# A change to a kernel

A Trainium2 kernel in raw Bass. Each change is traced through the code before it is run; then its result is given, and at the end why.

## The inputs

From the reference program:

~~~python
kernel_name = 'mk_gnn_preln_d2_gnn_r8_c2b661'
~~~

The reference program's inputs, by name, type and shape:

~~~text
x: float32 [6250, 256]
src: int32 [106250]
dst: int32 [106250]
edge_type_16: int32 [106250]
L0_gnn_W_w: float32 [256, 256]
L0_gnn_W_b: float32 [256]
L0_gnn_a: float32 [256]
L1_gnn_W_r: float32 [16, 256, 256]
L1_gnn_W0_w: float32 [256, 256]
L1_gnn_W0_b: float32 [256]
~~~

## The kernel

This version passes the check below. Parts that the changes do not touch are left out, as marked.

~~~python
from contextlib import ExitStack
import numpy as np
import concourse.bass as bass
from concourse import mybir
F32 = mybir.dt.float32
BF16 = mybir.dt.bfloat16
I32 = mybir.dt.int32
ALU = mybir.AluOpType
ACT = mybir.ActivationFunctionType
AX = mybir.AxisListType
P = 128
NODES, DIM, HEADS, HD, RELS, EDGES = 6250, 256, 2, 128, 16, 106250
TILES = -(-NODES // P)
# ... lines 14 to 17 left out
CCOL = 50
CHUNKS = ECOL // CCOL
SORTS = 2
ALLC = SORTS * CHUNKS
GRAN = 8
GCOLS = -(-(EPART * CCOL + TILES * (GRAN - 1)) // (P * GRAN))
HI = GCOLS * GRAN
SUB = 4
GROUP = SUB * P
GPG = GROUP // GRAN
UNROLL = 4
MAXGRAN = (EDGES + CHUNKS * TILES * (GRAN - 1)) // GRAN
GROUPS = (MAXGRAN + TILES * (GPG - 1)) // GPG
GROUPS = -(-GROUPS // UNROLL) * UNROLL
REGION = GROUPS * GPG + CHUNKS * GCOLS * P
PADLOC = 1000.0
BIG = float(2.0 ** 100)
SLOPE = 0.2
EPS = 1e-5
TW = 260
HW = HD + 1
TCOL = 2 * HW
class Step:
    def __init__(self, v, least, rnd):
        self.v, self.least, self.round = v, least, rnd
    def slot(self, ring):
        return self.least % ring
    def past(self, n):
        return self.least >= n
def repeat(eng, n, unroll, stages):
    lags = [lag for lag, _ in stages]
    first = -(-(max(lags) + unroll) // unroll) * unroll
    rounds = max(0, (n - first) // unroll)
    def static(j):
        for lag, fn in stages:
            if 0 <= j - lag < n:
                fn(Step(j - lag, j - lag, (j - lag) // unroll))
    for j in range(first):
        static(j)
    if rounds:
        with eng.Fori(0, rounds) as it:
            for u in range(unroll):
                for lag, fn in stages:
                    base = first + u - lag
                    fn(Step(it * unroll + base, base, it + base // unroll))
    for j in range(first + rounds * unroll, n + max(lags)):
        static(j)
def build(nc, A, out):
    ctx = ExitStack()
    with ctx:
        def sb(name, shape, dt=F32):
            return ctx.enter_context(nc.sbuf_tensor(name, shape, dt))
        def sem(name):
            return ctx.enter_context(nc.semaphore(name))
        wh_table = nc.dram_tensor("wh_table", [TILES * P, TW], F32, kind="Internal").ap()
        rel_table = nc.dram_tensor("rel_table", [TILES * P * RELS, DIM], F32, kind="Internal").ap()
        records = nc.dram_tensor("records", [SORTS * REGION, GRAN], F32, kind="Internal").ap()
        gtile_dram = nc.dram_tensor("gtile_dram", [SORTS, 3 * P], I32, kind="Internal").ap()
        X = sb("X", [P, TILES, DIM])
# ... lines 77 to 82 stand in the diff
        rstd = sb("rstd", [P, TILES])
        nbias = sb("nbias", [P, TILES])
        eps = sb("eps", [P, 1])
# ... lines 86 to 92 stand in the diff
        class Carve:
            def __init__(self, at=0):
                self.at = at
            def __call__(self, shape, dt=F32):
                n = int(np.prod(shape))
                w = n if dt in (F32, I32) else -(-n // 2)
                v = arena[:, self.at:self.at + w]
# ... lines 100 to 108 left out
        def psum(stack, name, shape, dt=F32):
            return stack.enter_context(nc.psum_tensor(name, shape, dt))
        carve = Carve()
        tile_hot = [carve([TILES, CCOL], BF16) for _ in range(2)]
        rank = [carve([TILES, CCOL]) for _ in range(2)]
        lo_hot = [carve([CCOL, P]) for _ in range(1)]
        hi_val = [carve([CCOL, HI]) for _ in range(1)]
        scan_keep = carve([TILES, CCOL], BF16)
        edge_tile = carve([SORTS, ECOL])
# ... lines 118 to 123 stand in the diff
        hbuf = [sb(f"hbuf{i}", [P, DIM]) for i in range(2)]
        hT = [sb(f"hT{i}", [P, 2, P]) for i in range(2)]
        proj = [sb(f"proj{i}", [P, TW + 2]) for i in range(2)]
        stats = sb("stats", [P, TILES, 6])
        Wx = sbe("Wx", [P, 2, TW + 2])
        abc = sbe("abc", [P, 2 * HD])
        w_in = sbe("w_in", [P, 2, DIM])
# ... lines 131 to 134 left out
        iota_i = sbe("iota_i", [P, P], I32)
        totals = [sbe(f"totals{i}", [P, TILES], BF16) for i in range(2)]
        gran_i = [sbe(f"gran_i{i}", [P, 2, TILES], I32) for i in range(2)]
        gran_f = [sbe(f"gran_f{i}", [P, 2, TILES]) for i in range(2)]
        pos_f = [sbe(f"pos_f{i}", [P, CCOL]) for i in range(2)]
        pos_i = [sbe(f"pos_i{i}", [P, 4, CCOL], I32) for i in range(2)]
        gran_n = sbe("gran_n", [P, TILES, ALLC])
# ... lines 142 to 148 stand in the diff
            pB = [psum(ps, f"pB{i}", [P, 512]) for i in range(2)]
            pC = [psum(ps, f"pC{i}", [P, 512]) for i in range(2)]
            edges_in, weights_in, x_in, zeroed = sem("edges_in"), sem("weights_in"), sem("x_in"), sem("zeroed")
            pool_c, consts, dve_c = sem("pool_c"), sem("consts"), sem("dve_c")
            x_padded, stats_done, std_done, ln_ready = (sem("x_padded"), sem("stats_done"), sem("std_done"), sem("ln_ready"))
            w_ready = sem("w_ready")
            h_ready, hT_ps, hT_ready, proj_ps, proj_ready = (sem("h_ready"), sem("hT_ps"), sem("hT_ready"),
                                                             sem("proj_ps"), sem("proj_ready"))
            proj_out = [sem(f"proj_out{i}") for i in range(2)]
            st_a = sem("st_a")
            sort_a, sort_c, sort_d = sem("sort_a"), sem("sort_c"), sem("sort_d")
            counted, ranked_in, hots, compact, packed_ready = (sem("counted"), sem("totals_ready"), sem("hots"),
                                                               sem("compact"), sem("packed_ready"))
            with nc.Block() as block:
                @block.sync
                def _(sp):
                    for n, name in enumerate(("src", "dst", "edge_type_16")):
                        sp.dma_start(edge_i[0:EPART, n, :], A[name].rearrange("(p c) -> p c", c=ECOL)).then_inc(edges_in, 16)
                    sp.wait_ge(x_padded, 1)
                    sp.dma_start(X[:, 0:FULL, :], A["x"][0:FULL * P, :].rearrange("(t p) d -> p t d", p=P)).then_inc(x_in, 16)
                    sp.dma_start(X[0:REST, FULL, :], A["x"][FULL * P:NODES, :]).then_inc(x_in, 16)
                    sp.dma_start(w_in[:, :, :], A["L0_gnn_W_w"].rearrange("(k p) n -> p k n", p=P)).then_inc(weights_in, 16)
                    sp.dma_start(abc[:, :], A["L0_gnn_a"].rearrange("(o n) -> o n", o=1).to_broadcast([P, 2 * HD])).then_inc(weights_in, 16)
                    sp.dma_start(b_in[:, :], A["L0_gnn_W_b"].rearrange("(o n) -> o n", o=1)).then_inc(weights_in, 16)
                    sp.wait_ge(x_padded, 2)
                    for s in range(SORTS):
                        rows = records[s * REGION:s * REGION + GROUPS * GPG, :].rearrange("(g r) w -> g (r w)", r=GPG)
                        for g in range(0, GROUPS, P):
                            m = min(P, GROUPS - g)
                            sp.dma_start(rows[g:g + m, :], zero[0:m, :]).then_inc(zeroed, 16)
                    def store(k):
                        sp.wait_ge(proj_ready, k.v + 1)
                        sp.dma_start(wh_table.rearrange("(t p) c -> t p c", p=P)[bass.ds(k.v, 1), :, :].rearrange("t p c -> p (t c)"),
                                     proj[k.slot(2)][:, 0:TW]).then_inc(proj_out[k.slot(2)], 16)
# ... lines 183 to 185 left out
                    sp.wait_ge(zeroed, 16 * SORTS * -(-GROUPS // P))
                @block.gpsimd
                def _(g):
                    g.iota(iota_i[:, :], pattern=[[1, P]], base=0, channel_multiplier=0).then_inc(pool_c, 1)
                    g.memset(ident[:, :], 0.0).then_inc(pool_c, 1)
# ... lines 191 to 197 left out
                def _(act):
                    act.wait_ge(stats_done, TILES)
                    act.activation(rstd[:, :], mv[:, :, 1], ACT.Sqrt, bias=eps[:, 0:1]).then_inc(std_done, 1)
                    act.wait_ge(ln_ready, 1)
                    def norm(k):
                        if k.past(2):
                            act.wait_ge(hT_ps, k.v - 1)
                        act.activation(hbuf[k.slot(2)][:, :], X[:, bass.ds(k.v, 1), :].rearrange("p t d -> p (t d)"), ACT.Relu,
                                       bias=nbias[:, bass.ds(k.v, 1)], scale=rstd[:, bass.ds(k.v, 1)]).then_inc(h_ready, 1)
# ... lines 207 to 211 left out
                    def move_proj(k):
                        act.wait_ge(proj_ps, k.v + 1)
                        if k.past(2):
                            act.wait_ge(proj_out[k.slot(2)], k.round * 16)
                        act.activation(proj[k.slot(2)][:, 0:TW], pP[k.slot(2)][:, 0:TW], ACT.Copy)
                        act.activation(SM[:, bass.ds(k.v, 1), 0:2].rearrange("p t c -> p (t c)"), pP[k.slot(2)][:, TW:TW + 2], ACT.Copy).then_inc(proj_ready, 1)
# ... lines 218 to 223 left out
                def layernorm_stats(v):
                    def one(k):
                        v.bn_stats(stats[:, bass.ds(k.v, 1), :].rearrange("p t c -> p (t c)"),
                                   X[:, bass.ds(k.v, 1), :].rearrange("p t d -> p (t d)")).then_inc(st_a, 1)
# ... lines 228 to 234 left out
                    v.scalar_tensor_tensor(nbias[:, :], mv[:, :, 0], -1.0, rstd[:, :], ALU.mult, ALU.mult).then_inc(ln_ready, 1)
                @block.vector
                def _(v):
                    n = [0]
                    def chain(ins):
                        n[0] += 1
# ... lines 241 to 247 stand in the diff
                    v.memset(one_row[:, :], 1.0)
                    v.memset(SM[:, :, 2:4], -BIG)
                    v.memset(scan_keep[:, :, :], 1.0)
                    v.memset(edge_tile[:, :, :], -1.0)
                    v.memset(edge_val[:, :, :], 0.0)
                    v.memset(Wx[:, :, :], 0.0)
                    chain(v.memset(row1[:, :], 0.0))
                    v.memset(scan_keep[:, :, 0:1], 0.0)
                    v.memset(row1[:, HD:HD + 1], 1.0)
                    v.memset(row1[:, HW + HD:HW + HD + 1], 1.0)
# ... lines 258 to 263 stand in the diff
                    chain(v.tensor_single_scalar(ints[E, 1, :], edge_i[E, 0, :], 127, ALU.bitwise_and))
                    v.tensor_copy(edge_tile[E, 0, :], ints[E, 0, :])
                    chain(v.scalar_tensor_tensor(edge_val[E, 0, :], edge_i[E, 1, :], float(P), ints[E, 1, :], ALU.mult, ALU.add))
                    chain(v.tensor_scalar(edge_val[E, 0, :], edge_val[E, 0, :], 1.0, None, ALU.add))
                    v.scalar_tensor_tensor(edge_val[E, 1, :], edge_i[E, 0, :], float(RELS), edge_i[E, 2, :], ALU.mult, ALU.add)
                    v.tensor_single_scalar(ints[E, 0, :], edge_i[E, 1, :], 7, ALU.arith_shift_right)
# ... lines 270 to 274 left out
                    for k in range(3):
                        w_rows, w_to = (w_in[:, k, :], Wx[:, k, :]) if k < 2 else (b_in[0:1, :], row1[0:1, :])
                        q = slice(0, P if k < 2 else 1)
                        for h in range(HEADS):
                            v.tensor_copy(w_to[:, h * HW:h * HW + HD], w_rows[:, h * HD:(h + 1) * HD])
                            for c, a in ((TCOL + h, HD), (TW + h, 0)):
                                chain(v.tensor_tensor_reduce(out=prod[q, :], in0=w_rows[:, h * HD:(h + 1) * HD], in1=abc[q, a:a + HD],
                                                             scale=1.0, scalar=0.0, op0=ALU.mult, op1=ALU.add,
# ... lines 283 to 286 left out
                    def count(k):
# ... lines 288 to 292 left out
                        v.tensor_tensor(tile_hot[sl], keys[:, None, :].to_broadcast([P, TILES, CCOL]),
                                        iota[:, 0:TILES, None].to_broadcast([P, TILES, CCOL]), ALU.is_equal).then_inc(sort_a, 1)
                        v.wait_ge(sort_a, 2 * k.v + 1)
                        v.tensor_tensor_scan(rank[sl].rearrange("p b t -> p (b t)"), scan_keep.rearrange("p b t -> p (b t)"),
                                             tile_hot[sl].rearrange("p b t -> p (b t)"), 0.0, ALU.mult, ALU.add).then_inc(sort_a, 1)
                        v.wait_ge(sort_a, 2 * k.v + 2)
                        v.tensor_copy(totals[sl][:, :], rank[sl][:, :, CCOL - 1]).then_inc(ranked_in, 1)
                    def place(k):
# ... lines 301 to 332 left out
                        v.tensor_tensor(hi_val[0], iota[:, None, 0:HI].to_broadcast([P, CCOL, HI]),
                                        pi[:, 3, :, None].to_broadcast([P, CCOL, HI]), ALU.is_equal).then_inc(sort_d, 1)
# ... lines 335 to 340 left out
                def _(pe):
                    pe.wait_ge(w_ready, 1)
                    def transpose_h(k):
# ... lines 344 to 346 left out
                        for j in range(2):
                            last = pe.transpose(pT[k.slot(2)][:, j, :], hbuf[k.slot(2)][:, j * P:(j + 1) * P], ident[:, :])
# ... lines 349 to 364 left out
                    def compaction(k):
# ... lines 366 to 368 left out
                        for t in range(CCOL):
                            last = pe.matmul(pC[k.slot(2)][:, 0:HI], lo_hot[0][:, t, :], hi_val[0][:, t, :], start=(t == 0), stop=(t == CCOL - 1))
                        last.then_inc(compact, 1)
                    repeat(pe, ALLC, 2, [(0, count), (1, compaction)])
        carve = Carve()
        after = carve([TILES, ALLC])
# ... lines 375 to 391 left out
        with ExitStack() as ps:
# ... lines 393 to 398 left out
            with nc.Block() as block:
                @block.gpsimd
                def _(g):
                    g.iota(gid_i, pattern=[[P, GCOLS]], base=0, channel_multiplier=1).then_inc(p2p, 1)
                    g.iota(group_i, pattern=[[P, 3]], base=0, channel_multiplier=1).then_inc(p2p, 1)
                    for s in range(SORTS):
                        g.iota(unused_i[:, s * CHUNKS:(s + 1) * CHUNKS], pattern=[[GCOLS * P, CHUNKS]],
                               base=s * REGION + GROUPS * GPG, channel_multiplier=0).then_inc(p2p, 1)
# ... lines 407 to 417 left out
                def _(act):
                    act.wait_ge(dest_ready, 1)
                    def stage(k):
                        sl = k.slot(2)
                        if k.past(2):
                            act.wait_ge(scattered[sl], k.round * (16 * GCOLS))
# ... lines 424 to 427 left out
                def _(sp):
# ... lines 429 to 432 left out
                    sp.wait_ge(gt_out, 16 * SORTS)
                    sp.dma_start(gtile[0:1, :, :], gtile_dram[:, 0:GROUPS].rearrange("(o s) g -> o s g", o=1)).then_inc(gt_in, 16)
                    sp.wait_ge(gt_in, 16)
                @block.vector
                def _(v):
# ... lines 438 to 472 left out
                    for s in range(SORTS):
                        cs = slice(s * CHUNKS, (s + 1) * CHUNKS)
                        full = [P, CHUNKS, GCOLS, TILES + 1]
                        chain(v.tensor_tensor(ge, gid[:, None, :, None].to_broadcast(full), gran_at[:, cs, None, :].to_broadcast(full), ALU.is_ge))
                        chain(v.tensor_tensor(ge, ge, delta[:, cs, None, :].to_broadcast(full), ALU.mult))
                        chain(v.tensor_reduce(dest[:, cs, :], ge, AX.X, ALU.add))
                    v.tensor_tensor(dest_i, dest, gid[:, None, :].to_broadcast([P, ALLC, GCOLS]), ALU.add).then_inc(dest_ready, 1)
# ... lines 480 to 485 stand in the diff
        QG = -(-GROUPS // P)
        rec_in = carve([SORTS, QG, GROUP])
        pk = carve([SORTS, GROUPS, SUB])
        nul = carve([GROUPS * SUB])
        qi = carve([GROUPS * SUB], I32)
        loc_i = carve([GROUPS * SUB], I32)
        rel_i = carve([GROUPS * SUB], I32)
# ... lines 493 to 495 left out
        with ExitStack() as ps:
            pR = [psum(ps, f"pR{i}", [P, SUB, P]) for i in range(2)]
            pD = [psum(ps, f"pD{i}", [P, 512]) for i in range(2)]
            rec_ld, rec_ps, rec_mv, p3, deg_hot, deg_ps, deg_add = (sem("rec_ld"), sem("rec_ps"), sem("rec_mv"), sem("p3"), sem("deg_hot"),
                                                                    sem("deg_ps"), sem("deg_add"))
            blocks = [(s, q) for s in range(SORTS) for q in range(QG)]
            with nc.Block() as block:
# ... lines 503 to 509 left out
                def _(pe):
                    pe.wait_ge(rec_ld, 16 * len(blocks))
                    for n, (s, q) in enumerate(blocks):
# ... lines 513 to 516 left out
                        for j in range(SUB):
                            last = pe.transpose(pR[n % 2][:, j, 0:m], view[:, j, :], ident[0:m, 0:m])
                        last.then_inc(rec_ps, 1)
                    def count(k):
# ... lines 521 to 523 left out
                        for c in range(SUB):
                            last = pe.matmul(pD[k.slot(2)][:, 0:RELS], node_hot[k.slot(2)][:, c, :], rel_hot[k.slot(2)][:, c, :],
                                             start=(c == 0), stop=(c == SUB - 1))
                        last.then_inc(deg_ps, 1)
                    repeat(pe, GROUPS, UNROLL, [(0, count)])
                @block.vector
                def _(v):
# ... lines 531 to 541 left out
                    for s in range(SORTS):
                        val = pk[:, s, :, :].rearrange("p g j -> p (g j)")
                        loc = slot_loc[s][:, :, :].rearrange("p g j -> p (g j)")
                        row = slot_idx[s][:, :, :].rearrange("p g j -> p (g j)")
                        v.tensor_scalar(nul, val, 0.0, PADLOC, ALU.is_equal, ALU.mult)
                        chain(v.tensor_scalar(qi, val, -1.0, 0.0, ALU.add, ALU.max))
# ... lines 548 to 553 stand in the diff
                        sl = k.slot(2)
                        if k.past(2):
                            v.wait_ge(deg_ps, k.v - 1)
                        for c in range(SUB):
                            v.tensor_scalar(node_hot[sl][:, c, :], iota[:, :], slot_loc[1][:, bass.ds(k.v, 1), c], None, ALU.is_equal)
                        v.tensor_tensor(rel_hot[sl], iota[:, None, 0:RELS].to_broadcast([P, SUB, RELS]),
                                        slot_rel[:, bass.ds(k.v, 1), :].rearrange("p g j -> p (g j)")[:, :, None].to_broadcast([P, SUB, RELS]), ALU.is_equal).then_inc(deg_hot, 1)
# ... lines 561 to 563 left out
                        if k.past(1):
                            v.wait_ge(deg_add, k.v)
                        d = deg[:, bass.ds(b, 1), :].rearrange("p t r -> p (t r)")
                        v.tensor_tensor(d, d, pD[k.slot(2)][:, 0:RELS], ALU.add).then_inc(deg_add, 1)
                    repeat(v, GROUPS, UNROLL, [(0, hot), (1, add)])
# ... lines 569 to 756 stand in the diff
            pH = [psum(ps, f"qH{i}", [P, 512]) for i in range(UNROLL)]
            w_ld, own_ready, d_c, x_c, x2_done, st2, st2_done, std2, ln2 = (sem(x) for x in (
                "w_ld", "own_ready", "d_c", "x_c", "x2_done", "st2", "st2_done", "std2", "ln2"))
            own_in = [sem(f"own_in{i}") for i in range(2)]
            own_used = sem("own_used")
            h2_ready, h2T_ps, h2T_ready, root_ps, root_add, rel_ps, w0_ps, w0_ready = (sem(x) for x in (
                "h2_ready", "h2T_ps", "h2T_ready", "root_ps", "root_add", "rel_ps", "w0_ps", "w0_ready"))
            rel_act, rel_dve = sem("rel_act"), sem("rel_dve")
            rel_st = [sem(f"rel_st{i}") for i in range(2)]
            with nc.Block() as block:
                @block.sync
                def _(sp):
# ... lines 769 to 771 left out
                    sp.dma_start(w0[:, :, :], A["L1_gnn_W0_w"].rearrange("(k p) n -> p k n", p=P)).then_inc(w_ld, 16)
# ... lines 773 to 788 left out
                def _(v):
                    den = acc[:, :, :].rearrange("p t (h w) -> p t h w", w=HW)[:, :, :, HD]
                    v.tensor_scalar(alone[:, :, :], den, 0.0, None, ALU.is_equal)
                    v.tensor_scalar(rden[:, :, :], den, 1e-30, None, ALU.max).then_inc(d_c, 1)
                    v.wait_ge(d_c, 1)
                    v.reciprocal(rden[:, :, :], rden[:, :, :]).then_inc(d_c, 1)
                    v.wait_ge(d_c, 2)
                    def residual(k):
                        t = bass.ds(k.v, 1)
                        for h in range(HEADS):
                            x = X[:, t, h * HD:(h + 1) * HD].rearrange("p t d -> p (t d)")
                            last = v.scalar_tensor_tensor(x, acc[:, t, h * HW:h * HW + HD].rearrange("p t d -> p (t d)"),
                                                          rden[:, t, h], x, ALU.mult, ALU.add)
                        last.then_inc(x_c, 1)
                        v.wait_ge(x_c, k.v + 1)
                        v.wait_ge(own_in[k.slot(2)], (k.round + 1) * 16)
                        for h in range(HEADS):
                            x = X[:, t, h * HD:(h + 1) * HD].rearrange("p t d -> p (t d)")
                            last = v.scalar_tensor_tensor(x, own[k.slot(2)][:, h * HW:h * HW + HD], alone[:, t, h], x, ALU.mult, ALU.add)
                        last.then_inc(own_used, 1)
                    def stat(k):
                        v.bn_stats(stats[:, bass.ds(k.v, 1), :].rearrange("p t c -> p (t c)"),
                                   X[:, bass.ds(k.v, 1), :].rearrange("p t d -> p (t d)")).then_inc(st2, 1)
# ... lines 812 to 820 left out
                    v.scalar_tensor_tensor(nbias[:, :], mv[:, :, 0], -1.0, rstd[:, :], ALU.mult, ALU.mult).then_inc(ln2, 1)
                    v.wait_ge(w0_ps, 1)
                    v.tensor_copy(W0T[:, :, :].rearrange("p k n -> p (k n)"), pO[0][:, :]).then_inc(w0_ready, 1)
# ... lines 824 to 841 left out
                def _(act):
# ... lines 843 to 845 left out
                    def norm(k):
                        if k.past(2):
                            act.wait_ge(h2T_ps, k.v - 1)
                        act.activation(hbuf[k.slot(2)][:, :], X[:, bass.ds(k.v, 1), :].rearrange("p t d -> p (t d)"), ACT.Relu,
                                       bias=nbias[:, bass.ds(k.v, 1)], scale=rstd[:, bass.ds(k.v, 1)]).then_inc(h2_ready, 1)
# ... lines 851 to 858 left out
                def _(pe):
                    pe.wait_ge(w_ld, 64)
                    for k in range(2):
                        for m in range(2):
                            last = pe.transpose(pO[0][:, k * DIM + m * P:k * DIM + (m + 1) * P], w0[:, m, k * P:(k + 1) * P], ident[:, :])
                    last.then_inc(w0_ps, 1)
                    pe.wait_ge(w0_ready, 1)
                    def transpose_h(k):
# ... lines 867 to 869 left out
                        for j in range(2):
                            last = pe.transpose(pT[0][:, j, :], hbuf[k.slot(2)][:, j * P:(j + 1) * P], ident[:, :])
                        last.then_inc(h2T_ps, 1)
                    def products(k):
# ... lines 874 to 880 left out
                        for j in range(8):
# ... lines 882 to 884 left out
                            for i in range(2):
                                last = pe.matmul(pH[j % 4][:, :], h[:, i, :], wr[:, i, j * 512:(j + 1) * 512], start=(i == 0), stop=(i == 1))
                            last.then_inc(rel_ps, 1)
                    repeat(pe, TILES, 2, [(0, transpose_h), (1, products)])
        carve = Carve()
# ... lines 890 to 896 left out
        with ExitStack() as ps:
# ... lines 898 to 904 left out
            with nc.Block() as block:
                @block.gpsimd
                def _(g):
                    def gather(k):
# ... lines 909 to 918 left out
                def _(act):
                    def index(k):
# ... lines 921 to 931 left out
                def _(pe):
                    def spread(k):
                        sl = k.slot(2)
                        pe.wait_ge(hot1, k.v + 1)
                        if k.past(2):
                            pe.wait_ge(ot1, k.v - 1)
                        for c in range(SUB):
                            last = pe.transpose(qX[sl][:, c, :], hot[sl][:, c, :], identb[:, :])
                        last.then_inc(hotT, 1)
                    def expand(k):
                        sl = k.slot(2)
                        b = pe.value_load(gtile[0:1, 1, bass.ds(k.v, 1)], min_val=0, max_val=TILES - 1)
                        pe.wait_ge(ot1, k.v + 1)
                        if k.past(2):
                            pe.wait_ge(w1_done, k.v - 1)
                        for c in range(SUB):
                            last = pe.matmul(qE[sl][:, c * RELS:(c + 1) * RELS], OT1[sl][:, c, :],
                                             inv_deg[:, bass.ds(b, 1), :].rearrange("p t r -> p (t r)"), start=True, stop=True)
                        last.then_inc(deg_ex, 1)
                    def aggregate(k):
# ... lines 952 to 956 left out
                        for c in range(SUB):
                            last = pe.matmul(qA[sl][:, 0:DIM], W1[sl][:, c, :], G1[k.slot(UNROLL)][:, c, :], start=(c == 0), stop=(c == SUB - 1))
# ... lines 959 to 961 left out
                def _(v):
# ... lines 963 to 971 left out
                    def weigh(k):
                        sl = k.slot(2)
                        v.wait_ge(deg_ex, k.v + 1)
                        v.wait_ge(hot1, k.v + 1)
                        if k.past(2):
                            v.wait_ge(w1_done, k.v - 1)
                        v.tensor_tensor(rprod[sl], rhot[sl], qE[sl][:, 0:SUB * RELS].rearrange("p (c r) -> p c r", r=RELS), ALU.mult).then_inc(w_c, 1)
                        v.wait_ge(w_c, 2 * k.v + 1)
                        v.tensor_reduce(wt[sl], rprod[sl], AX.X, ALU.add).then_inc(w_c, 1)
                        v.wait_ge(w_c, 2 * k.v + 2)
                        if k.past(2):
                            v.wait_ge(agg1, k.v - 1)
                        for c in range(SUB):
                            last = v.tensor_scalar(W1[sl][:, c, :], iota[:, :], slot_loc[1][:, bass.ds(k.v, 1), c], wt[sl][:, c:c + 1], ALU.is_equal, ALU.mult)
                        last.then_inc(w1_done, 1)
# ... lines 987 to 1015 left out
~~~

## The check

Each version is built for the chip and then run in the instruction-level simulator with its race detector on. The run must end, and the outputs must be finite and agree with the reference within bounds. A version can fail by a data race, a semaphore race, a deadlock, NaN or inf, wrong values, a read of memory that it has not written, or a refusal by the build. The simulator fills memory that was never written with NaN and refuses most reads of bytes that still belong to an earlier tile.

## Change 1, to the kernel above

~~~diff
--- before.py
+++ after.py
@@ -77,6 +77,7 @@
         ident = sb("ident", [P, P])
         identb = sb("identb", [P, P], BF16)
         iota = sb("iota", [P, P])
+        iotab = sb("iotab", [P, P], BF16)
         gtile = sb("gtile", [1, SORTS, GROUPS], I32)
         SM = sb("SM", [P, TILES, 4])
         mv = sb("mv", [P, TILES, 2])
@@ -86,7 +87,7 @@
         ones_row = sb("ones_row", [1, P])
         row1 = sb("row1", [1, TW + 2])
         row2 = sb("row2", [1, DIM])
-        ARENA = 25500
+        ARENA = 28200
         arena = sb("arena", [P, ARENA])
         ACCW = TILES * TCOL
         acc = arena[:, 0:ACCW].rearrange("p (t c) -> p t c", c=TCOL)
@@ -118,6 +119,7 @@
         edge_val = carve([SORTS, ECOL])
         edge_i = carve([3, ECOL], I32)
         ints = carve([2, ECOL], I32)
+        zero = carve([512])
         early = ctx.enter_context(ExitStack())
         def sbe(name, shape, dt=F32):
             return early.enter_context(nc.sbuf_tensor(name, shape, dt))
@@ -142,7 +144,6 @@
         gran_at = sbe("gran_at", [P, ALLC, TILES + 1])
         packed = sbe("packed", [P, ALLC, GCOLS, GRAN])
         one_row = sbe("one_row", [P, TILES])
-        zero = sbe("zero", [P, 512])
         with ExitStack() as ps:
             pT = [psum(ps, f"pT{i}", [P, 2, P]) for i in range(2)]
             pP = [psum(ps, f"pP{i}", [P, 512]) for i in range(2)]
@@ -241,7 +242,7 @@
                         ins.then_inc(dve_c, 1)
                         v.wait_ge(dve_c, n[0])
                     v.memset(X[:, FULL, :], 0.0).then_inc(x_padded, 1)
-                    v.memset(zero[:, :], 0.0).then_inc(x_padded, 1)
+                    v.memset(zero, 0.0).then_inc(x_padded, 1)
                     v.memset(eps[:, :], EPS)
                     v.memset(ones_row[:, :], 1.0)
                     v.memset(allone[:, :], 1.0)
@@ -258,6 +259,7 @@
                     v.wait_ge(pool_c, 5)
                     v.tensor_copy(iota[:, :], iota_i[:, :])
                     v.tensor_copy(identb[:, :], ident[:, :])
+                    v.tensor_copy(iotab[:, :], iota_i[:, :])
                     E = slice(0, EPART)
                     v.wait_ge(edges_in, 48)
                     v.tensor_single_scalar(ints[E, 0, :], edge_i[E, 0, :], 7, ALU.arith_shift_right)
@@ -480,6 +482,7 @@
         early.close()
         slot_idx = [sb(f"slot_idx{s}", [P, GROUPS, SUB], I32) for s in range(SORTS)]
         slot_loc = [sb(f"slot_loc{s}", [P, GROUPS, SUB]) for s in range(SORTS)]
+        slot_locb = [sb(f"slot_locb{s}", [P, GROUPS, SUB], BF16) for s in range(SORTS)]
         slot_rel = sb("slot_rel", [P, GROUPS, SUB])
         inv_deg = sb("inv_deg", [P, TILES, RELS])
         carve = Carve()
@@ -548,6 +551,7 @@
                         v.tensor_single_scalar(row, qi, 7, ALU.arith_shift_right)
                         chain(v.tensor_single_scalar(loc_i, qi, P - 1, ALU.bitwise_and))
                         chain(v.tensor_tensor(loc, loc_i, nul, ALU.add))
+                        v.tensor_copy(slot_locb[s][:, :, :].rearrange("p g j -> p (g j)"), loc)
                     chain(v.tensor_single_scalar(rel_i, slot_idx[1][:, :, :].rearrange("p g j -> p (g j)"), RELS - 1, ALU.bitwise_and))
                     chain(v.tensor_copy(slot_rel[:, :, :].rearrange("p g j -> p (g j)"), rel_i))
                     def hot(k):
@@ -569,188 +573,201 @@
                     v.wait_ge(deg_add, GROUPS)
                     chain(v.tensor_scalar(deg, deg, 1.0, None, ALU.max))
                     v.reciprocal(inv_deg[:, :, :], deg)
+        RING = 6
         carve = Carve(ACCW)
-        G = [carve([SUB, TW]) for _ in range(UNROLL)]
-        neg = [carve([SUB, P]) for _ in range(2)]
-        tm = [carve([HEADS, SUB, P]) for _ in range(2)]
-        OT = [carve([SUB, P]) for _ in range(2)]
-        WH = [carve([HEADS, SUB, P]) for _ in range(2)]
-        idx_ring = [sb(f"idx_ring{i}", [P, SUB], I32) for i in range(UNROLL)]
-        tmax = [sb(f"tmax{i}", [P, 2]) for i in range(2)]
-        cand = [sb(f"cand{i}", [P, 2]) for i in range(2)]
-        cand2 = [sb(f"cand2{i}", [P, 2]) for i in range(2)]
-        drop = [sb(f"drop{i}", [P, 2]) for i in range(2)]
-        fade = [sb(f"fade{i}", [P, 2]) for i in range(2)]
-        ez = [[sb(f"ez{i}{j}", [P, SUB, 2]) for j in range(4)] for i in range(2)]
-        ex = [sb(f"ex{i}", [P, SUB, 2]) for i in range(2)]
+        G = [carve([SUB, TW]) for _ in range(RING)]
+        member = [carve([SUB, P]) for _ in range(RING)]
+        other = [carve([SUB, P], BF16) for _ in range(RING)]
+        masked = [carve([HEADS, SUB, P]) for _ in range(2)]
+        weight = [carve([HEADS, SUB, P]) for _ in range(2)]
+        idx_ring = [sb(f"idx_ring{i}", [P, SUB], I32) for i in range(RING)]
+        tile_max = [sb(f"tile_max{i}", [P, HEADS]) for i in range(2)]
+        above = [sb(f"above{i}", [P, HEADS]) for i in range(2)]
+        drop = [sb(f"drop{i}", [P, HEADS]) for i in range(2)]
+        fade = [sb(f"fade{i}", [P, HEADS]) for i in range(3)]
+        z = [sb(f"z{i}", [P, SUB, HEADS]) for i in range(2)]
+        e_rec = [sb(f"e_rec{i}", [P, SUB, HEADS]) for i in range(RING)]
+        expo = [sb(f"expo{i}", [P, SUB, HEADS]) for i in range(2)]
+        DVE_MASKS = 2
         with ExitStack() as ps:
             pX = [psum(ps, f"pX{i}", [P, HEADS, SUB, P]) for i in range(2)]
             pA = [psum(ps, f"pA{i}", [P, 512]) for i in range(2)]
-            pE = [psum(ps, f"pE{i}", [P, 512]) for i in range(2)]
-            idx_ready, neg_ready, tm_ready, tmT_ps, ot_ready, m_ready, fade_ready, ex_ps, z_ready, ex_ready, w_done, agg_ps, acc_done = (
-                sem(x) for x in ("idx_ready", "neg_ready", "tm_ready", "tmT_ps", "ot_ready", "m_ready", "fade_ready", "ex_ps", "z_ready",
-                                 "ex_ready", "w_done", "agg_ps", "acc_done"))
-            b_c, c_c, a_init = sem("b_c"), sem("c_c"), sem("a_init")
-            got = [sem(f"got{i}") for i in range(UNROLL)]
+            pM = psum(ps, "pM", [P, SUB, P], BF16)
+            pS = psum(ps, "pS", [P, 512])
+            (acc_zero, idx_ready, other_ready, otherT, member_ready, s_rec, z_ready, e_ready, mask_act, mask_dve, maskedT, reduced, above_ready,
+             m_ready, drop_ready, fade_ready, m_rec, expo_ready, weight_ready, agg_ps, acc_done) = (sem(x) for x in (
+                 "acc_zero", "idx_ready", "other_ready", "otherT", "member_ready", "s_rec", "z_ready", "e_ready", "mask_act", "mask_dve",
+                 "maskedT", "reduced", "above_ready", "m_ready", "drop_ready", "fade_ready", "m_rec", "expo_ready", "weight_ready",
+                 "agg_ps", "acc_done"))
+            got = [sem(f"got{i}") for i in range(RING)]
             with nc.Block() as block:
                 @block.gpsimd
                 def _(g):
                     def gather(k):
-                        sl = k.slot(UNROLL)
+                        sl = k.slot(RING)
                         g.wait_ge(idx_ready, k.v + 1)
-                        if k.past(UNROLL):
-                            g.wait_ge(agg_ps, k.v - (UNROLL - 1))
+                        if k.past(RING):
+                            g.wait_ge(agg_ps, k.v - (RING - 1))
                         g.nop(nofuse=True)
                         for c in range(SUB):
                             g.indirect_dma_start(G[sl][:, c, :], None, wh_table,
                                                  bass.IndirectOffsetOnAxis(ap=idx_ring[sl][:, c:c + 1], axis=0)).then_inc(got[sl], 16)
-                    repeat(g, GROUPS, UNROLL, [(0, gather)])
+                    repeat(g, GROUPS, RING, [(0, gather)])
                 @block.scalar
                 def _(act):
                     def index(k):
-                        sl = k.slot(UNROLL)
-                        if k.past(UNROLL):
+                        sl = k.slot(RING)
+                        if k.past(RING):
                             act.wait_ge(got[sl], k.round * (16 * SUB))
                         act.copy(idx_ring[sl][:, :], slot_idx[0][:, bass.ds(k.v, 1), :].rearrange("p g j -> p (g j)")).then_inc(idx_ready, 1)
+                    def weigh(k):
+                        act.wait_ge(expo_ready, k.v + 1)
+                        if k.past(2):
+                            act.wait_ge(agg_ps, k.v - 1)
+                        for h in range(HEADS):
+                            for c in range(SUB):
+                                last = act.activation(weight[k.slot(2)][:, h, c, :], other[k.slot(RING)][:, c, :], ACT.Exp,
+                                                      bias=expo[k.slot(2)][:, c, h:h + 1], scale=-BIG)
+                        last.then_inc(weight_ready, 1)
                     def fades(k):
-                        act.wait_ge(m_ready, k.v + 1)
-                        if k.past(2):
-                            act.wait_ge(acc_done, k.v - 1)
-                        act.activation(fade[k.slot(2)][:, :], drop[k.slot(2)][:, :], ACT.Exp).then_inc(fade_ready, 1)
-                    def exps(k):
-                        act.wait_ge(z_ready, k.v + 1)
-                        if k.past(2):
-                            act.wait_ge(w_done, k.v - 1)
-                        act.activation(ex[k.slot(2)][:, :, :], ez[k.slot(2)][3][:, :, :], ACT.Exp).then_inc(ex_ready, 1)
+                        act.wait_ge(drop_ready, k.v + 1)
+                        if k.past(3):
+                            act.wait_ge(acc_done, k.v - 2)
+                        act.activation(fade[k.slot(3)][:, :], drop[k.slot(2)][:, :], ACT.Exp).then_inc(fade_ready, 1)
                     def mask(k):
-                        sl = k.slot(2)
-                        act.wait_ge(neg_ready, k.v + 1)
-                        act.wait_ge(got[k.slot(UNROLL)], (k.round + 1) * (16 * SUB))
-                        if k.past(2):
-                            act.wait_ge(tmT_ps, k.v - 1)
-                        for c in range(SUB):
-                            for h in range(HEADS):
-                                last = act.activation(tm[sl][:, h, c, :], neg[sl][:, c, :], ACT.Identity,
-                                                      bias=G[k.slot(UNROLL)][:, c, TCOL + h:TCOL + h + 1])
-                        last.then_inc(tm_ready, 1)
-                    repeat(act, GROUPS, UNROLL, [(0, index), (3, mask), (4, fades), (4, exps)])
+                        act.wait_ge(e_ready, k.v + 1)
+                        if k.past(2):
+                            act.wait_ge(maskedT, k.v - 1)
+                        for n in range(DVE_MASKS, HEADS * SUB):
+                            h, c = divmod(n, SUB)
+                            last = act.activation(masked[k.slot(2)][:, h, c, :], other[k.slot(RING)][:, c, :], ACT.Identity,
+                                                  bias=e_rec[k.slot(RING)][:, c, h:h + 1], scale=-BIG)
+                        last.then_inc(mask_act, 1)
+                    repeat(act, GROUPS, RING, [(0, index), (7, weigh), (6, fades), (4, mask)])
                 @block.tensor
                 def _(pe):
-                    def spread(k):
-                        sl = k.slot(2)
-                        pe.wait_ge(tm_ready, k.v + 1)
-                        if k.past(2):
-                            pe.wait_ge(ot_ready, k.v - 1)
+                    def transpose_other(k):
+                        pe.wait_ge(other_ready, k.v + 1)
+                        if k.past(1):
+                            pe.wait_ge(member_ready, k.v)
+                        for c in range(SUB):
+                            last = pe.transpose(pM[:, c, :], other[k.slot(RING)][:, c, :], identb[:, :])
+                        last.then_inc(otherT, 1)
+                    def expand(k, first, width, to, ready):
+                        b = pe.value_load(gtile[0:1, 0, bass.ds(k.v, 1)], min_val=0, max_val=TILES - 1)
+                        pe.wait_ge(ready, k.v + 1)
+                        for c in range(SUB):
+                            last = pe.matmul(pS[:, to + HEADS * c:to + HEADS * (c + 1)], member[k.slot(RING)][:, c, :],
+                                             SM[:, bass.ds(b, 1), first:first + width].rearrange("p t c -> p (t c)"), start=True, stop=True)
+                        return last
+                    def expand_s(k):
+                        if k.past(1):
+                            pe.wait_ge(z_ready, k.v)
+                        expand(k, 0, HEADS, 0, member_ready).then_inc(s_rec, 1)
+                    def expand_m(k):
+                        if k.past(1):
+                            pe.wait_ge(expo_ready, k.v)
+                        expand(k, HEADS, HEADS, HEADS * SUB, m_ready).then_inc(m_rec, 1)
+                    def transpose_masked(k):
+                        pe.wait_ge(mask_act, k.v + 1)
+                        pe.wait_ge(mask_dve, k.v + 1)
+                        if k.past(2):
+                            pe.wait_ge(reduced, k.v - 1)
                         for h in range(HEADS):
                             for c in range(SUB):
-                                last = pe.transpose(pX[sl][:, h, c, :], tm[sl][:, h, c, :], ident[:, :])
-                        last.then_inc(tmT_ps, 1)
-                    def expand(k):
-                        sl = k.slot(2)
-                        b = pe.value_load(gtile[0:1, 0, bass.ds(k.v, 1)], min_val=0, max_val=TILES - 1)
-                        pe.wait_ge(ot_ready, k.v + 1)
-                        pe.wait_ge(m_ready, k.v + 1)
-                        if k.past(2):
-                            pe.wait_ge(z_ready, k.v - 1)
-                        for c in range(SUB):
-                            last = pe.matmul(pE[sl][:, 4 * c:4 * c + 4], OT[sl][:, c, :], SM[:, bass.ds(b, 1), :].rearrange("p t c -> p (t c)"),
-                                             start=True, stop=True)
-                        last.then_inc(ex_ps, 1)
+                                last = pe.transpose(pX[k.slot(2)][:, h, c, :], masked[k.slot(2)][:, h, c, :], ident[:, :])
+                        last.then_inc(maskedT, 1)
                     def aggregate(k):
                         sl = k.slot(2)
-                        pe.wait_ge(w_done, k.v + 1)
+                        pe.wait_ge(weight_ready, k.v + 1)
+                        pe.wait_ge(got[k.slot(RING)], (k.round + 1) * (16 * SUB))
                         if k.past(2):
                             pe.wait_ge(acc_done, k.v - 1)
                         for h in range(HEADS):
                             for c in range(SUB):
-                                last = pe.matmul(pA[sl][:, h * HW:(h + 1) * HW], WH[sl][:, h, c, :],
-                                                 G[k.slot(UNROLL)][:, c, h * HW:(h + 1) * HW], start=(c == 0), stop=(c == SUB - 1))
+                                last = pe.matmul(pA[sl][:, h * HW:(h + 1) * HW], weight[sl][:, h, c, :],
+                                                 G[k.slot(RING)][:, c, h * HW:(h + 1) * HW], start=(c == 0), stop=(c == SUB - 1))
                         last.then_inc(agg_ps, 1)
-                    repeat(pe, GROUPS, UNROLL, [(0, spread), (1, expand), (2, aggregate)])
+                    repeat(pe, GROUPS, RING, [(5, transpose_masked), (2, transpose_other), (6, expand_m), (3, expand_s), (7, aggregate)])
                 @block.vector
                 def _(v):
-                    v.memset(arena[:, 0:ACCW], 0.0).then_inc(a_init, 1)
-                    v.wait_ge(a_init, 1)
-                    def hide(k):
-                        sl = k.slot(2)
-                        if k.past(2):
-                            v.wait_ge(tm_ready, k.v - 1)
-                        for c in range(SUB):
-                            last = v.tensor_scalar(neg[sl][:, c, :], iota[:, :], slot_loc[0][:, bass.ds(k.v, 1), c], -BIG, ALU.not_equal, ALU.mult)
-                        last.then_inc(neg_ready, 1)
-                    def maxima(k):
-                        sl = k.slot(2)
-                        b = v.value_load(gtile[0:1, 0, bass.ds(k.v, 1)], min_val=0, max_val=TILES - 1)
-                        v.wait_ge(tmT_ps, k.v + 1)
-                        v.tensor_reduce(tmax[sl][:, :], pX[sl][:, :, :, :].rearrange("p h c e -> p h (c e)"), AX.X, ALU.max).then_inc(b_c, 1)
-                        if k.past(2):
-                            v.wait_ge(ex_ps, k.v - 1)
-                        v.tensor_scalar(OT[sl], pX[sl][:, 0, :, :], -BIG / 2, None, ALU.is_gt).then_inc(ot_ready, 1)
-                        S = SM[:, bass.ds(b, 1), 0:2].rearrange("p t c -> p (t c)")
-                        M = SM[:, bass.ds(b, 1), 2:4].rearrange("p t c -> p (t c)")
-                        v.wait_ge(b_c, 4 * k.v + 1)
-                        v.tensor_tensor(cand[sl][:, :], tmax[sl][:, :], S, ALU.add).then_inc(b_c, 1)
-                        v.wait_ge(b_c, 4 * k.v + 2)
-                        v.scalar_tensor_tensor(cand2[sl][:, :], cand[sl][:, :], SLOPE, cand[sl][:, :], ALU.mult, ALU.max).then_inc(b_c, 1)
-                        v.wait_ge(b_c, 4 * k.v + 3)
+                    v.memset(arena[:, 0:ACCW], 0.0).then_inc(acc_zero, 1)
+                    v.wait_ge(acc_zero, 1)
+                    full = [P, SUB, P]
+                    def tile_register(k):
+                        return v.value_load(gtile[0:1, 0, bass.ds(k.v, 1)], min_val=0, max_val=TILES - 1)
+                    def others(k):
+                        if k.past(RING):
+                            v.wait_ge(weight_ready, k.v - (RING - 1))
+                        v.tensor_tensor(other[k.slot(RING)], iotab[:, None, :].to_broadcast(full),
+                                        slot_locb[0][:, bass.ds(k.v, 1), :].rearrange("p g j -> p (g j)")[:, :, None].to_broadcast(full),
+                                        ALU.not_equal).then_inc(other_ready, 1)
+                    def members(k):
+                        v.wait_ge(otherT, k.v + 1)
+                        if k.past(RING):
+                            v.wait_ge(m_rec, k.v - (RING - 1))
+                        v.tensor_scalar(member[k.slot(RING)], pM[:, :, :], -1.0, 1.0, ALU.mult, ALU.add).then_inc(member_ready, 1)
+                    def score(k):
+                        v.wait_ge(s_rec, k.v + 1)
+                        v.wait_ge(got[k.slot(RING)], (k.round + 1) * (16 * SUB))
+                        v.tensor_tensor(z[k.slot(2)][:, :, :], G[k.slot(RING)][:, :, TCOL:TCOL + HEADS],
+                                        pS[:, 0:HEADS * SUB].rearrange("p (c h) -> p c h", h=HEADS), ALU.add).then_inc(z_ready, 1)
+                    def leaky(k):
+                        v.wait_ge(z_ready, k.v + 1)
+                        v.scalar_tensor_tensor(e_rec[k.slot(RING)][:, :, :], z[k.slot(2)][:, :, :], SLOPE, z[k.slot(2)][:, :, :],
+                                               ALU.mult, ALU.max).then_inc(e_ready, 1)
+                    def mask(k):
+                        v.wait_ge(e_ready, k.v + 1)
+                        if k.past(2):
+                            v.wait_ge(maskedT, k.v - 1)
+                        for n in range(DVE_MASKS):
+                            h, c = divmod(n, SUB)
+                            last = v.tensor_scalar(masked[k.slot(2)][:, h, c, :], other[k.slot(RING)][:, c, :], -BIG,
+                                                   e_rec[k.slot(RING)][:, c, h:h + 1], ALU.mult, ALU.add)
+                        last.then_inc(mask_dve, 1)
+                    def reduce(k):
+                        v.wait_ge(maskedT, k.v + 1)
+                        v.tensor_reduce(tile_max[k.slot(2)][:, :], pX[k.slot(2)][:, :, :, :].rearrange("p h c e -> p h (c e)"), AX.X, ALU.max).then_inc(reduced, 1)
+                    def running(k):
+                        b = tile_register(k)
+                        M = SM[:, bass.ds(b, 1), HEADS:2 * HEADS].rearrange("p t c -> p (t c)")
+                        v.wait_ge(reduced, k.v + 1)
                         if k.past(1):
                             v.wait_ge(m_ready, k.v)
-                        v.tensor_tensor(tmax[sl][:, :], cand2[sl][:, :], M, ALU.max).then_inc(b_c, 1)
-                        v.wait_ge(b_c, 4 * k.v + 4)
+                            v.wait_ge(m_rec, k.v)
+                        v.tensor_tensor(above[k.slot(2)][:, :], M, tile_max[k.slot(2)][:, :], ALU.subtract).then_inc(above_ready, 1)
+                        v.tensor_tensor(M, M, tile_max[k.slot(2)][:, :], ALU.max).then_inc(m_ready, 1)
+                    def drops(k):
+                        v.wait_ge(above_ready, k.v + 1)
                         if k.past(2):
                             v.wait_ge(fade_ready, k.v - 1)
-                        v.tensor_tensor(drop[sl][:, :], M, tmax[sl][:, :], ALU.subtract).then_inc(c_m, 1)
-                        if k.past(1):
-                            v.wait_ge(ex_ps, k.v)
-                        v.wait_ge(c_m, k.v + 1)
-                        v.tensor_tensor(M, cand2[sl][:, :], M, ALU.max).then_inc(m_ready, 1)
-                    def exponents(k):
-                        sl = k.slot(2)
-                        t = G[k.slot(UNROLL)][:, :, TCOL:TCOL + 2]
-                        e = pE[sl][:, 0:4 * SUB].rearrange("p (c w) -> p c w", w=4)
-                        z = ez[sl]
-                        v.wait_ge(ex_ps, k.v + 1)
-                        v.wait_ge(got[k.slot(UNROLL)], (k.round + 1) * (16 * SUB))
-                        v.tensor_tensor(z[0][:, :, :], t, e[:, :, 0:2], ALU.add).then_inc(c_c, 1)
-                        v.wait_ge(c_c, 3 * k.v + 1)
-                        v.scalar_tensor_tensor(z[1][:, :, :], z[0][:, :, :], SLOPE, z[0][:, :, :], ALU.mult, ALU.max).then_inc(c_c, 1)
-                        v.wait_ge(c_c, 3 * k.v + 2)
-                        v.tensor_tensor(z[2][:, :, :], z[1][:, :, :], e[:, :, 2:4], ALU.subtract).then_inc(c_c, 1)
-                        v.wait_ge(c_c, 3 * k.v + 3)
-                        if k.past(2):
-                            v.wait_ge(ex_ready, k.v - 1)
-                        v.tensor_scalar(z[3][:, :, :], z[2][:, :, :], 0.0, None, ALU.min).then_inc(z_ready, 1)
-                    def weigh(k):
-                        sl = k.slot(2)
-                        v.wait_ge(ex_ready, k.v + 1)
-                        if k.past(2):
-                            v.wait_ge(agg_ps, k.v - 1)
-                        for h in range(HEADS):
-                            for c in range(SUB):
-                                last = v.tensor_scalar(WH[sl][:, h, c, :], iota[:, :], slot_loc[0][:, bass.ds(k.v, 1), c],
-                                                       ex[sl][:, c, h:h + 1], ALU.is_equal, ALU.mult)
-                        last.then_inc(w_done, 1)
+                        v.tensor_scalar(drop[k.slot(2)][:, :], above[k.slot(2)][:, :], 0.0, None, ALU.min).then_inc(drop_ready, 1)
+                    def exponent(k):
+                        v.wait_ge(m_rec, k.v + 1)
+                        if k.past(2):
+                            v.wait_ge(weight_ready, k.v - 1)
+                        v.tensor_tensor(expo[k.slot(2)][:, :, :], e_rec[k.slot(RING)][:, :, :],
+                                        pS[:, HEADS * SUB:2 * HEADS * SUB].rearrange("p (c h) -> p c h", h=HEADS), ALU.subtract).then_inc(expo_ready, 1)
                     def add(k):
-                        sl = k.slot(2)
-                        b = v.value_load(gtile[0:1, 0, bass.ds(k.v, 1)], min_val=0, max_val=TILES - 1)
+                        b = tile_register(k)
                         v.wait_ge(agg_ps, k.v + 1)
                         v.wait_ge(fade_ready, k.v + 1)
                         if k.past(1):
                             v.wait_ge(acc_done, k.v)
                         for h in range(HEADS):
                             a = acc[:, bass.ds(b, 1), h * HW:(h + 1) * HW].rearrange("p t c -> p (t c)")
-                            last = v.scalar_tensor_tensor(a, a, fade[sl][:, h:h + 1], pA[sl][:, h * HW:(h + 1) * HW], ALU.mult, ALU.add)
+                            last = v.scalar_tensor_tensor(a, a, fade[k.slot(3)][:, h:h + 1], pA[k.slot(2)][:, h * HW:(h + 1) * HW], ALU.mult, ALU.add)
                         last.then_inc(acc_done, 1)
-                    c_m = sem("c_m")
-                    repeat(v, GROUPS, UNROLL, [(3, maxima), (0, hide), (3, exponents), (4, add), (3, weigh)])
+                    repeat(v, GROUPS, RING, [(6, reduce), (2, others), (6, running), (4, score), (3, members), (6, drops), (4, leaky),
+                                             (8, add), (6, exponent), (4, mask)])
         carve = Carve(ACCW)
         wr = carve([2, RELS * DIM])
         rel_out = [arena[:, 0:RELS * DIM], arena[:, RELS * DIM:2 * RELS * DIM]]
-        W0T = sb("W0T", [P, 2, DIM])
-        w0 = sb("w0", [P, 2, DIM])
-        own = [sb(f"own{i}", [P, TW]) for i in range(2)]
-        rden = sb("rden", [P, TILES, HEADS])
-        alone = sb("alone", [P, TILES, HEADS])
+        W0T = carve([2, DIM])
+        w0 = carve([2, DIM])
+        own = [carve([TW]) for _ in range(2)]
+        rden = carve([TILES, HEADS])
+        alone = carve([TILES, HEADS])
         with ExitStack() as ps:
             pT = [psum(ps, f"qT{i}", [P, 2, P]) for i in range(1)]
             pO = [psum(ps, f"qO{i}", [P, 512]) for i in range(1)]
~~~

### Trace

1. Hunks in order.
 - New SBUF `iotab` (bf16).
 - `ARENA` goes from 25500 to 28200 words.
 - `zero` moves from `sbe` into the arena carve, and its memset changes with it.
 - A copy fills `iotab` from `iota_i`.
 - New `slot_locb` per sort, filled by a copy from `loc`.
 - The attention block is rewritten: `RING = 6`; rings `G`, `member`, `other`, `e_rec`; pairs `masked`, `weight`, `z`, `expo`, `drop`; `fade` has three slots; PSUM is `pX` x2, `pA` x2, `pM`, `pS`; most semaphores and stage lags change.
 - `W0T`, `w0`, `own`, `rden`, `alone` become arena carves.

2. Constants: TILES = 49, ACCW = 49*258 = 12642. With ECOL = 850 and EPART = 125 (106250 edges; those lines are left out), CHUNKS = 17, GCOLS = 7, HI = 56, GROUPS = 268.

3. Does the arena hold each carve?
 - First stage: 2450 + 4900 + 6400 + 2800 + 1225 + 1700 + 1700 + 2550 + 1700 + 512 = 25937 words.
 - Attention: 12642 + 6240 + 3072 + 1536 + 2048 + 2048 = 27586.
 - Layer 1: 12642 + 8192 + 512 + 512 + 520 + 98 + 98 = 22574.
 - All are below 28200. The whole SBUF total cannot be formed, since several allocations are left out. The arena adds 10800 bytes, partly offset by moving `zero` and the layer 1 tensors.

4. Is `zero` written before it is read, and kept until the stores end? `v.memset(zero, 0.0).then_inc(x_padded, 1)` precedes `sp.wait_ge(x_padded, 2)`, and SP ends on `sp.wait_ge(zeroed, ...)`. No printed carve of that stage overlaps it.

5. Are the bf16 keys exact? `iotab` holds 0..127. `slot_locb` holds 0..127, or 1000 for padding since `qi` is clamped to 0; 1000 is a multiple of 4 and exact in bf16 at that magnitude. `loc` is chained before its copy, and the readers are in a later block.

6. Does the unroll of 6 fit 268? `repeat` rounds `first` up to a multiple of 6, steps by 6, and finishes statically. Slots modulo 2, 3 and 6 keep their value across a step of 6, and `round` counts by 6, matching `got[k.slot(RING)]` with 64 per use.

7. Deadlock? Take tick j on DVE: reduce(j-6), others(j-2), running(j-6), score(j-4), members(j-3), drops(j-6), leaky(j-4), add(j-8), exponent(j-6), mask(j-4).
 - reduce needs `maskedT` from PE tick j-1; that needs masks of ACT and DVE tick j-2.
 - score needs `s_rec` from PE tick j-1. members needs `otherT` from PE tick j-1.
 - add needs aggregate(j-8) of PE tick j-1, which needs weigh(j-8) on ACT tick j-1, which needs exponent(j-8) of DVE tick j-2.
 - exponent(j-6) needs expand_m(j-6) in PE tick j. Before it PE runs transpose_masked(j-5), fed by tick j-1, and transpose_other(j-2), which needs others(j-2) and members(j-3); both stand earlier in DVE tick j.
 - gather(k) waits for aggregate(k-6), far behind. No cycle appears.

8. Ring reuse. others(k) waits for weigh(k-6), the last reader. members(k) waits for expand_m(k-6). `masked` waits for `maskedT` of k-2, `weight` for `agg_ps` of k-2, `fade` for `acc_done` of k-3, `expo` for `weight_ready` of k-2. running(k) rewrites M only after `v.wait_ge(m_rec, k.v)`, so expand_m(k-1) has read it. These close.

9. Arithmetic. `other` is 1 off the member and 0 on it, so `scale=-BIG` plus bias gives -2^100 or e. A row with no member gets maximum -2^100 against M = -2^100, difference 0. Padding weight is exp(-2^100) = 0. The first `fade` is exp of a huge negative, 0, on zeroed `acc`. Values stay finite and follow a running softmax.

10. PSUM operands. `pX` takes 4 KiB each, two banks; `pA` two banks, `pM` one, `pS` one: eight in all. `pM` is bf16 with bf16 input, a unit-step even transpose; VectorE may read bf16 from PSUM. `pX`: reduce(k) reads one slot while PE writes the other, in different banks. `pM` is single, and `pe.wait_ge(member_ready, k.v)` keeps the next transpose behind the read.

11. `pS` is a single bank with two users. expand_s writes columns 0:8, read by score; expand_m writes 8:16, read by exponent. Does each half's read get ordered against the other half's write? The Trainium skill's PSUM page says that a TensorE write and a VectorE read in the same bank and quadrant collide even at disjoint columns, so ordering must be by bank.
 - expand_m(j-6) against score(j-4): in steady ticks transpose_other(j-2) first waits for members(j-3), issued after score(j-4) on the in-order DVE. This pair is ordered there.
 - In the drain, at j = 270, transpose_other(268) does not exist. expand_m(264) waits for `m_ready` 265 and `expo_ready` 264, neither of which follows score(266). The ordering is gone.

12. The other pair: expand_s(j-3) against exponent(j-6). Take j = 20. PE runs expand_m(14), then directly expand_s(17).
 - expand_s(17) waits `z_ready >= 17`, score(16), and `member_ready >= 18`, members(17). Both come earlier in DVE tick 20 than exponent(14).
 - exponent(14) waits `m_rec >= 15`, satisfied as soon as expand_m(14) completes, and `weight_ready >= 13`.
 - No wait makes expand_s(17) follow `expo_ready` 15, and none makes exponent(14) follow `s_rec` 18.
 Thus PE writes columns 0:8 of `pS` while DVE may read columns 8:16 in all the same partitions. This recurs in nearly every tick; the release of exponent by `m_rec` falls exactly when PE starts expand_s. Only the DVE work of drops, leaky and add may delay the read.

13. Could `start=True` damage the other half? The flag clears bits, not data, and nothing in `pS` accumulates, so values survive apart from the collision.

14. Remaining: the layer 1 carves begin after the attention block and are written there by DMA or DVE; `rden` and `alone` are written before `residual`. ACT's `mask` and DVE's `mask` write disjoint pieces and PE waits for both.

15. Weighing: the values, waits, rings and space found in print hold. The one fault is step 12, with its drain twin in step 11: two engines on one PSUM bank with no ordering, present on every trip of the loop. The byte ranges do not overlap, so it is met only where bank conflicts count. The forecast is a data race by PSUM bank conflict on `pS`; the remaining doubt is whether the overlap is caught at bank granularity.

Verdict before the run: it fails with a data race (chance of passing: 42 in 100).

### Result

The version failed with a data race.

~~~text
PsumBankConflict: PSUM bank conflict (core 0): DVE READ(pS) and the earlier PE WRITE(pS) both use PSUM bank 7, partitions 0-31, and nothing orders them: the earlier instruction is PE instruction #3165 and engine DVE is only synchronized with PE instructions through #3161.
Prior Instruction I-3276 :  PE Matmult out=[dt.float32@pS_set+6:[[512, 128], [1, 2]]] in=[dt.float32@SM_set:R[PE_tmp_3271][[196, 128], [1, 2]], dt.float32@arena_set+20802:[[28200, 128], [1, 128]]] start_tensor_calc=True stop_tensor_calc=True tile_size=(128, 128) tile_position=(0, 0)  update:S[s_rec]++1
Current Instruction I-5274 : DVE TensorTensor wait:S[m_rec]>=1 out=[dt.float32@expo0_set:[[8, 128], [1, 8]]] in=[dt.float32@e_rec0_set:[[8, 128], [1, 8]], dt.float32@pS_set+8:[[512, 128], [1, 8]]] op=AluOpType.subtract  update:S[expo_ready]++1
~~~

## Trying a fix

Steps 12 and 11 found it. PE #3165, the last `expand_s` matmul (`pS_set+6`), has no order with I-5274, `exponent` reading `pS_set+8`; DVE knows PE only through #3161. The repair tried here makes `expand_s` follow `exponent`, and `expand_m` follow `score` in the drain too.

~~~diff
--- before.py
+++ after.py
@@ -664,4 +664,6 @@
                         if k.past(1):
                             pe.wait_ge(z_ready, k.v)
+                        if k.past(3):
+                            pe.wait_ge(expo_ready, k.v - 2)
                         expand(k, 0, HEADS, 0, member_ready).then_inc(s_rec, 1)
                     def expand_m(k):
@@ -759,5 +761,5 @@
                             last = v.scalar_tensor_tensor(a, a, fade[k.slot(3)][:, h:h + 1], pA[k.slot(2)][:, h * HW:(h + 1) * HW], ALU.mult, ALU.add)
                         last.then_inc(acc_done, 1)
-                    repeat(v, GROUPS, RING, [(6, reduce), (2, others), (6, running), (4, score), (3, members), (6, drops), (4, leaky),
+                    repeat(v, GROUPS, RING, [(6, reduce), (2, others), (4, score), (6, running), (3, members), (6, drops), (4, leaky),
                                              (8, add), (6, exponent), (4, mask)])
         carve = Carve(ACCW)
~~~

`expand_s(k)` now follows `exponent(k-3)`, which needs only `expand_m(k-3)`, earlier on PE, and work of the tick before. With `score` ahead of `running`, `m_ready` puts `expand_m` behind `score`, also at ticks 270 and 271. Each `pS` read already waits for the latest earlier write. No cycle or missing count appears, and no space is added. The remaining risk is a fault in the later stages that this race hid, partly in left-out lines. Chance of passing: 85 in 100.

The patched version passed the check.

The run confirms that the two edits together are enough for the check; neither was tested alone, and the patched version was not run on a chip. It cures the fault for both pairs on `pS`. It gives up the overlap of `expand_s(k)` with `exponent(k-3)`, and `m_ready` now also waits behind `score`. Waiting on `z_ready` in `expand_m`, capped in the drain, would be another place for the second order.

## Why change 1 failed

The deciding rule is the one in the Trainium skill's PSUM page: a collision is judged by bank and quadrant, so disjoint columns do not help. Before the change `pE` alternated two banks, and `expand` waited on `z_ready` of the group that last used its slot. On a chip an actual overlap would also do harm: the page reports an error and wrong reader data. Whether these two do overlap there was not tried.

The trace in hindsight. The forecast was right. Step 12 decided it, in the static first ticks at j = 6. The sums 25937, 27586 and 22574, GROUPS = 268 and eight banks recount correctly, though EPART and ECOL rest on left-out lines, as step 2 says. The result settles the doubt of step 15: between two engines in PSUM the checker judges by bank and quadrant, not by bytes. The drain pair of step 11 (`expand_m(264)` against `score(266)`) follows from the code but was not reached by the failing run; the patched version orders it through `m_ready`.

To carry over. When a change lets two pipeline stages share one PSUM bank, check that any two accesses to it from different engines that share a 32-partition quadrant are ordered, whatever the columns, in the first ticks, the steady loop and the drain ticks.
